# A change to a kernel

A Trainium2 kernel in raw Bass. Each change is traced through the code before it is run; then its result is given, and at the end why.

## The inputs

The reference program's inputs, by name, type and shape:

~~~text
x: float32 [8, 256, 256]
ctx_2048: float32 [8, 77, 512]
mask_BxS2_ik0: int32 [8, 77]
mask_BxS2_if0: int32 [8, 77]
L0_xattn_b: float32 [1]
L0_ffn_gate_w: float32 [256, 8]
L0_ffn_Wg: float32 [8, 256, 704]
L0_ffn_Wu: float32 [8, 256, 704]
L0_ffn_Wd: float32 [8, 704, 256]
L0_ffn_Sg: float32 [256, 352]
L0_ffn_Su: float32 [256, 352]
L0_ffn_Sd: float32 [352, 256]
L1_xattn_W_in: float32 [256, 256]
L1_xattn_b_in: float32 [256]
L1_xattn_g_res: float32 [256]
L1_xattn_g_init: float32 [512]
L1_ffn_gate_w: float32 [32, 256]
L1_ffn_e_bias: float32 [32]
L1_ffn_up_w: float32 [32, 128, 256]
L1_ffn_down_w: float32 [32, 256, 128]
L1_ffn_shared_up_w: float32 [512, 256]
L1_ffn_shared_down_w: float32 [256, 512]
~~~

## The kernel

This version passes the check below. Parts that the changes do not touch are left out, as marked.

~~~python
from contextlib import ExitStack
import numpy as np
import concourse.bass as bass
from concourse import mybir
F32 = mybir.dt.float32
F32R = mybir.dt.float32r
BF16 = mybir.dt.bfloat16
I32 = mybir.dt.int32
U32 = mybir.dt.uint32
ALU = mybir.AluOpType
ACT = mybir.ActivationFunctionType
AX = mybir.AxisListType
P = 128
B, S, D = 8, 256, 256
NT = B * S // P
NG = NT // 4
KV = 77
NH, DH = 8, 32
E0, I0, IS0 = 8, 704, 352
E1 = 32
NBLK = NT * 2 + E0 - 1
WE = 4 * I0 + 6 * D
WSH = 4 * IS0 + 3 * D
C1 = 36
SC = 4
RING = 3 * SC
EARLY = 12
LATE = NT - EARLY
LAG = 2
EPS = 1e-5
RSQ_MAGIC = 1597463007.0
CI = 0
CL = CI + P
CT = CL + 77
CT2 = CT + 77
CIO = CT2 + 512
CTC = CIO + NBLK
CJ = CTC + 2
CS1 = CJ + 1
CTR = CS1 + 32
CIM = CTR + P
CLO = CIM + 16
NC_ = CLO + 64
def shape_constants():
    c = np.zeros((P, NC_), np.float32)
    c[:, CI:CI + P] = np.eye(P, dtype=np.float32)
    eps = np.float32(0.001)
    dt = -np.log(-np.expm1(-eps), dtype=np.float32)
    a = np.exp(-dt, dtype=np.float32)
    b = np.exp(-eps, dtype=np.float32)
    j = np.arange(KV)
    gap = j[None, :] - j[:, None]
    low = np.where(gap >= 0, np.float64(a) ** np.maximum(gap, 0), 0.0) * np.float64(b)
    c[:KV, CL:CL + KV] = np.where(low < 1e-37, 0.0, low)
    c[:KV, CT:CT + KV] = gap >= 0
    t = np.arange(S)
    for k in range(2):
        c[:, CT2 + k * S:CT2 + (k + 1) * S] = (np.arange(P)[:, None] + k * P) <= t[None, :]
# ... lines 59 to 68 left out
class Queue:
    def __init__(self, sem):
        self.sem, self.count, self.items, self.met = sem, 0, [], {}
    def __call__(self, fn, *after, sig=True):
        for w in after:
            if w is None:
                continue
            sem, value = w
            if self.met.get(sem.name, 0) < value:
                self.met[sem.name] = value
                self.items.append((None, sem, value))
        self.items.append((fn, self.sem if sig else None, 1))
        if sig:
            self.count += 1
        return (self.sem, self.count)
    def wait(self, w):
        sem, value = w
        if self.met.get(sem.name, 0) < value:
            self.met[sem.name] = value
            self.items.append((None, sem, value))
    def dma(self, fn, sem, value, *after):
        self(fn, *after, sig=False)
        self.items[-1] = (fn, sem, 16)
        return (sem, value)
    def issue(self, eng):
        for fn, sem, value in self.items:
            if fn is None:
                eng.wait_ge(sem, value)
            else:
                ins = fn(eng)
                if sem is not None:
                    ins.then_inc(sem, value)
def build(nc, x, ctxt, mask, plT, b0, gate0, w0, w0s, winT, b_in, g_res, g_init, gate1, e_bias, w1, consts, out):
    xd = x.rearrange("b (s p) d -> p (b s) d", p=P)
    od = out.rearrange("b (s p) d -> p (b s) d", p=P)
    DX = nc.dram_tensor("sorted_x", (NBLK * P, D), F32).ap()
    DY = nc.dram_tensor("sorted_y", (NBLK * P, D), F32).ap()
    DS = nc.dram_tensor("patches", (2, KV + 1, B * D), F32).ap()
    with ExitStack() as st:
        def alloc(st, name, shape, dt=F32):
            return st.enter_context(nc.sbuf_tensor(name, shape, dt))
        def sb(name, shape, dt=F32):
            return alloc(st, name, shape, dt)
        def sem(name):
            return st.enter_context(nc.semaphore(name))
        pe, act, dve, pool, sp = (Queue(sem("s_" + n)) for n in ("pe", "act", "dve", "pool", "sp"))
        X = sb("X", [P, NT, D])
        CC = sb("CC", [P, NC_])
        IDB = sb("IDB", [P, P], BF16)
        TRB = sb("TRB", [P, P], BF16)
        ONB = sb("ONB", [P, P], BF16)
        EB = sb("EB", [P, 32])
        B0 = sb("B0", [P, 1])
        G0 = sb("G0", [P, 2, 8])
        G1 = sb("G1", [P, 2, 32])
        G1H = sb("G1H", [P, 2, 32], F32R)
        G1L = sb("G1L", [P, 2, 32], F32R)
        GR = sb("GR", [P, 2])
        BNS = sb("BNS", [P, 4, 6])
        MV = sb("MV", [P, NT, 2])
        VE = sb("VE", [P, NT])
        RS = sb("RS", [P, NT])
        RT = sb("RT", [P, NT])
        RI = sb("RI", [P, NT], I32)
        RI2 = sb("RI2", [P, NT], I32)
        R2 = sb("R2", [P, NT])
        XT = sb("XT", [P, 2, 2, P])
        XTR = sb("XTR", [P, 2, 2, P])
        M8 = sb("M8", [P, 8])
        RD = sb("RD", [P, 8])
        PR = sb("PR", [P, 4, NT])
        SLOT = sb("SLOT", [P, 2, NT], U32)
        TAB = sb("TAB", [1, NBLK], I32)
        PB = st.enter_context(nc.psum_tensor("PB", [P, 8, 512], F32))
        s_x = [sem(f"s_x{i}") for i in range(NG)]
        s_in = {n: sem("s_in_" + n) for n in ("cc", "b0", "ctx0", "ctx1", "mask", "pl", "sm", "gi", "bin", "win", "ws", "w5", "w4", "dp")}
        s_w = [sem(f"s_w{i}") for i in range(4)]
        s_st = [sem(f"s_st{i}") for i in range(2)]
        s_xs = [sem(f"s_xs{i}") for i in range(3)]
        s_zero, s_spill, s_out = (sem(n) for n in ("s_zero", "s_spill", "s_out"))
        s_sc = [sem(f"s_sc{i}") for i in range(NG)]
        s_ga = [sem(f"s_ga{i}") for i in range(4)]
        ident = CC[:, CI:CI + P]
        one = ExitStack()
        BIG = alloc(one, "BIG", [P, E0, WE])
        WS = alloc(one, "WS", [P, WSH])
        WK = alloc(one, "WK", [P, 5152])
        ROOM = BIG[:, 5:8, :].rearrange("p e c -> p (e c)")
        CX = ROOM[0:KV, 0:4096].rearrange("k (b d) -> k b d", b=B)
        A = ROOM[:, 4096:8320]
        DPA = ROOM[0:KV + 1, 8320:10368].rearrange("k (b d) -> k b d", b=B)
        SELA = ROOM[0:KV + 1, 10368:12416]
        MB = ROOM[:, 12416:13032]
        SS = WK[:, 0:2 * NH * KV].rearrange("p (a h k) -> p a h k", a=2, h=NH)
        PT = WK[0:KV, 1232:2256]
        OT = WK[:, 2256:2512].rearrange("p (h d) -> p h d", h=NH)
        KB = WK[:, 2512:3744].rearrange("p (b c h k) -> p b c h k", b=2, c=2, h=4)
        VA = WK[0:KV, 3744:4272].rearrange("k (b h d) -> k b h d", b=2, h=NH)
        XN = WK[:, 4272:4784].rearrange("p (a d) -> p a d", a=2)
        GI = ROOM[0:KV, 13032:13056]
        MI = WK[:, 0:B * KV].bitcast(I32)
        XNA = BIG[:, 4, 0:NT * D].rearrange("p (t d) -> p t d", t=NT)
        PLT = WK[0:KV, 4784:4792]
        PLI = WK[0:KV, 4792:4800].bitcast(I32)
        GI = WK[0:KV, 4800:5056]
        def load(name, k, dst, src, q=sp, *after):
            return q.dma(lambda e: e.dma_start(dst, src), s_in[name], 16 * k, *after)
        t_x = [sp.dma(lambda e: e.dma_start(X[:, 0:4, :], xd[:, 0:4, :]), s_x[0], 16)] + [None] * (NG - 1)
        t_cc = load("cc", 1, CC[:], consts)
        cxd = ctxt.rearrange("b k d -> k b d")
        t_mask = load("mask", 1, MI, mask.rearrange("b k -> (b k)").partition_broadcast(P), act)
        t_b0 = load("b0", 1, B0[:], b0.partition_broadcast(P))
        t_cx = [load("ctx0", 1, CX[:, 0:2, :], cxd[:, 0:2, :], act), load("ctx1", 1, CX[:, 2:B, :], cxd[:, 2:B, :], act)]
        t_pl = load("pl", 1, PLI, plT, act)
        t_gi = load("gi", 1, GI, g_init[0:D].partition_broadcast(KV), act)
        for g in range(1, NG):
            t_x[g] = sp.dma(lambda e, g=g: e.dma_start(X[:, 4 * g:4 * g + 4, :], xd[:, 4 * g:4 * g + 4, :]), s_x[g], 16)
        load("sm", 1, EB[:], e_bias.partition_broadcast(P))
        load("sm", 2, GR[:], g_res)
# ... lines 188 to 190 left out
        t_bin = load("bin", 1, DPA[KV:KV + 1, :, :], b_in.unsqueeze(0).unsqueeze(0).broadcast_to([1, B, D]))
        t_wsh = load("ws", 1, WS[:], w0s)
        t_w = [sp.dma(lambda e, j=j: e.dma_start(BIG[:, j, :], w0[j]), s_w[j], 16) for j in range(4)]
        def whole(steps):
            while True:
                try:
                    next(steps)
                except StopIteration as end:
                    return end.value
        def rsqrt_steps(v, y, *after):
            n, m = v.shape[-1], v.shape[0]
            ri, ri2, rt = RI[0:m, 0:n], RI2[0:m, 0:n], RT[0:m, 0:n]
            t = dve(lambda e: e.tensor_scalar(ri, v.bitcast(I32), 1, None, ALU.logical_shift_right), *after)
            yield 0
            t = dve(lambda e: e.tensor_scalar(ri2, ri, -1.0, RSQ_MAGIC, ALU.mult, ALU.add), t)
            for k in range(3):
                y0 = ri2.bitcast(F32) if k == 0 else y
                yield 0
                t = dve(lambda e, y0=y0: e.scalar_tensor_tensor(rt, y0, -0.5, y0, ALU.mult, ALU.mult), t)
                yield 0
                t = dve(lambda e: e.tensor_tensor(rt, rt, v, ALU.mult), t)
                yield 0
                t = dve(lambda e, y0=y0: e.scalar_tensor_tensor(y, rt, 1.5, y0, ALU.add, ALU.mult), t)
            return t
        def rsqrt(v, y, *after):
            return whole(rsqrt_steps(v, y, *after))
# ... lines 217 to 225 left out
        def stats(tile, *after):
            k = len(bn) % 4
            t = dve(lambda e: e.bn_stats(BNS[:, k, :], X[:, tile, :]), *after, bn[-4] if len(bn) > 3 else None)
            bn.append(dve(lambda e: e.bn_aggr(MV[:, tile, :], BNS[:, k, :]), t))
            return bn[-1]
        def rstd_of(a, b, *after):
            t = dve(lambda e: e.tensor_scalar(VE[:, a:b], MV[:, a:b, 1], EPS, None, ALU.add), *after)
            return rsqrt(VE[:, a:b], RS[:, a:b], t)
        T_RS = {}
        def first_norm(g):
            t = None
            for i in range(4 * g, 4 * g + 4):
                t = stats(i, t_x[g], t)
            t = rstd_of(4 * g, 4 * g + 4, t)
            T_RS[g] = dve(lambda e: e.tensor_scalar(R2[:, 4 * g:4 * g + 4], RS[:, 4 * g:4 * g + 4],
                                                    float(DH) ** -0.5, None, ALU.mult), t)
        PLB = A[0:KV, 256:256 + B * P].rearrange("k (b p) -> k b p", b=B)
        ROW = A[:, 1280:1280 + B * KV].rearrange("p (u k) -> p u k", u=2)
        HIT = A[:, 1900:1900 + B * KV].rearrange("p (u k) -> p u k", u=2)
        MK = A[:, 2520:2536].rearrange("p (k b) -> p k b", k=2)
        MKB = A[:, 2540:2540 + 16 * KV].rearrange("p (k b j) -> p k b j", k=2, b=B)
        CS = A[0:KV, 3780:3780 + 6 * B].rearrange("k (b s) -> k b s", b=B)
        CM = A[0:KV, 3830:3830 + 2 * B].rearrange("k (b s) -> k b s", b=B)
        CV = A[0:KV, 3850:3858]
        CR = A[0:KV, 3860:3868]
        F = {}
        def job_row(u):
            if u == 0:
                t = dve(lambda e: e.tensor_copy(PLT, PLI), t_pl)
                F["plb"] = dve(lambda e: e.tensor_copy(PLB, PLT.unsqueeze(2).broadcast_to([KV, B, P])), t, t_z)
            for b in range(4):
                t = pe(lambda e, b=b: e.matmul(PB[:, 7, b * KV:(b + 1) * KV], PLB[:, 4 * u + b, :],
                                               CC[0:KV, CT:CT + KV], start=True, stop=True), F["plb"], t_cc,
                       F.get("b7"))
            F["b7"] = dve(lambda e: e.tensor_scalar(ROW[:, u, :], PB[:, 7, 0:4 * KV], -1.0, None, ALU.add), t)
        def job_neg():
            t = dve(lambda e: e.tensor_scalar(HIT, ROW, 0.0, float(S), ALU.is_lt, ALU.mult), F["b7"])
            F["row"] = dve(lambda e: e.tensor_tensor(ROW, ROW, HIT, ALU.add), t)
        def job_mark(k):
            t = dve(lambda e: e.tensor_scalar(HIT, ROW, CC[:, CTC + k:CTC + k + 1], None, ALU.is_equal), F["row"])
            t = dve(lambda e: e.tensor_reduce(MK[:, k, :], HIT.rearrange("p u (b k) -> p (u b) k", k=KV), AX.X,
                                              ALU.max), t)
            F["mk"] = dve(lambda e: e.tensor_copy(MKB[:, k, :, :], MK[:, k, :].unsqueeze(2).broadcast_to([P, B, KV])), t)
            if k == 1:
                F["one"] = dve(lambda e: e.memset(SELA, 1.0))
        def job_cnt(q):
            for b in (2 * q, 2 * q + 1):
                for k in range(2):
                    t = pe(lambda e, b=b, k=k: e.matmul(
                        PB[0:KV, 7, (b % 2) * S:(b % 2 + 1) * S], MKB[:, k, b, :],
                        CC[:, CT2 + k * S:CT2 + (k + 1) * S], start=(k == 0), stop=(k == 1)), F["mk"], F["b7"])
            s = SELA[0:KV, q * 512:(q + 1) * 512]
            F["b7"] = dve(lambda e: e.tensor_scalar(s, PB[0:KV, 7, :], -1.0, 0.0, ALU.add, ALU.max), t, F["one"])
            F["sel"] = dve(lambda e: e.tensor_scalar(s, s, float(KV - 1), CC[0:KV, CJ:CJ + 1],
                                                     ALU.min, ALU.is_equal), F["b7"])
        def job_cstat(q):
            for b in (2 * q, 2 * q + 1):
                t = dve(lambda e, b=b: e.bn_stats(CS[:, b, :], CX[:, b, :]), *t_cx)
                t = dve(lambda e, b=b: e.bn_aggr(CM[:, b, :], CS[:, b, :]), t)
            F["cm"] = t
        def job_crs():
            t = dve(lambda e: e.tensor_tensor(CV, CM[:, :, 0], CM[:, :, 0], ALU.mult), F["cm"])
            t = dve(lambda e: e.tensor_tensor(CV, CV, CM[:, :, 1], ALU.add), t)
            t = dve(lambda e: e.tensor_scalar(CV, CV, EPS, None, ALU.add), t)
            F["cr"] = rsqrt(CV, CR, t)
        HP = A[0:KV, 256:256 + 1024].rearrange("k (q b d) -> k q b d", q=2, b=2)
        def job_hp(q):
            for b in range(2):
                F["hp"] = dve(lambda e, b=b: e.scalar_tensor_tensor(
                    HP[:, q % 2, b, :], CX[:, 2 * q + b, 0:D], CR[:, 2 * q + b:2 * q + b + 1], GI,
                    ALU.mult, ALU.mult), F["cr"], t_gi, F["mk"], F.get(("dp", q - 2)))
        def job_dp(q):
            F[("dp", q)] = pe(lambda e: e.matmul(PB[0:KV, 7, :], CC[0:KV, CL:CL + KV],
                                                 HP[:, q % 2, :, :].rearrange("k b d -> k (b d)"),
                                                 start=True, stop=True), F["hp"], F["b7"])
            F["b7"] = act(lambda e: e.activation(DPA[0:KV, 2 * q:2 * q + 2, :].rearrange("k b d -> k (b d)"),
                                                 PB[0:KV, 7, :], ACT.Copy), F[("dp", q)])
# ... lines 303 to 307 left out
        TK = [{} for _ in range(NT)]
        def tk(i, what):
            return TK[i].get(what) if 0 <= i < NT else None
        def att_keys(b):
            for c in range(2):
                t = pe(lambda e, c=c: e.transpose(PB[:, 0, c * 80:c * 80 + KV], CX[:, b, c * P:(c + 1) * P],
                                                  CC[0:KV, CI:CI + KV]), t_cx[b > 1], t_cc, tk(2 * b - 1, "kb"), F.get(("n2", 0)))
            for j in range(4):
                t2 = act(lambda e, j=j: e.activation(
                    KB[32 * j:32 * j + 32, b % 2, :, j, :],
                    PB[32 * j:32 * j + 32, 0, 0:160].rearrange("p (c k) -> p c k", c=2)[:, :, 0:KV], ACT.Copy),
                    t, t_kb0, tk(2 * b - 3, "L"))
            for i in (2 * b, 2 * b + 1):
                TK[i]["kb"] = F["kb"] = t2
        def att_values(b):
            t3 = pool(lambda e: e.tensor_scalar(
                VA[:, b % 2, :, 0:DH], CX[:, b, D:2 * D].rearrange("k (h d) -> k h d", h=NH), 1.0, 0.0,
                ALU.mult, ALU.add), t_va0, t_cx[b > 1], tk(2 * b - 3, "pv"))
            for i in (2 * b, 2 * b + 1):
                TK[i]["va"] = t3
        def att0(i):
            g = TK[i]
            g["xn"] = dve(lambda e: e.tensor_scalar(XN[:, i % 2, :], X[:, i, :], MV[:, i, 0:1], R2[:, i:i + 1],
                                                    ALU.subtract, ALU.mult), T_RS[i // 4], tk(i - 2, "tq"))
        def att1(i):
            g = TK[i]
            for c in range(2):
                g["tq"] = pe(lambda e, c=c: e.transpose(PB[:, 1, c * P:(c + 1) * P], XN[:, i % 2, c * P:(c + 1) * P],
                                                        ident), g["xn"], tk(i - 1, "xt"), F.get(("n2", 1)))
            g["xt"] = F["xt"] = act(lambda e: e.activation(XT[:, i % 2, :, :].rearrange("p c t -> p (c t)"), PB[:, 1, 0:D],
                                                 ACT.Copy), g["tq"], tk(i - 2, "L"))
            if i % 2 == 0:
                att_keys(i // 2)
# ... lines 341 to 356 left out
        def att2x(i):
            s = SS[:, i % 2, :, :]
            TK[i]["ex"] = act(lambda e: e.activation(s, s, ACT.Exp), TK[i]["s2"])
        def att3(i):
            g = TK[i]
            for h in range(NH):
                g["tp"] = pe(lambda e, h=h: e.transpose(PB[0:KV, 4 + h // 4, (h % 4) * P:(h % 4 + 1) * P],
                                                        SS[:, i % 2, h, :], ident), g["ex"], tk(i - 1, "pt"))
            g["pt"] = act(lambda e: e.activation(PT, PB[0:KV, 4:6, :].rearrange("p u c -> p (u c)"), ACT.Copy),
                          g["tp"], tk(i - 1, "pv"))
# ... lines 367 to 380 left out
        def att5(i):
            TK[i]["st"] = stats(i, TK[i]["o2"])
        T_R2 = {}
        N2 = [{} for _ in range(NT)]
        def n2(i, what):
            return N2[i].get(what) if 0 <= i < NT else None
        def router1(i):
            N2[i]["xn"] = dve(lambda e: e.tensor_scalar(XNA[:, i, :], X[:, i, :], MV[:, i, 0:1], RS[:, i:i + 1],
                                                        ALU.subtract, ALU.mult), T_R2[i // 4])
        def router2(i):
            g, k = N2[i], i % 2
            for c in range(2):
                t = pe(lambda e, c=c: e.transpose(PB[:, k, 256 + c * P:256 + (c + 1) * P],
                                                  XNA[:, i, c * P:(c + 1) * P], ident),
                       g["xn"], F["xt"] if k else F["kb"], n2(i - 2, "xt"))
            g["xt"] = F["n2", k] = act(lambda e: e.activation(XTR[:, k, :, :].rearrange("p c t -> p (c t)"),
                                                              PB[:, k, 256:512], ACT.Copy), t, n2(i - 2, "r"))
        def router3(i):
            for c in range(2):
                N2[i]["r"] = pe(lambda e, c=c: e.matmul(PB[:, 6, 264 + i * 8:264 + (i + 1) * 8], XTR[:, i % 2, c, :],
                                                        G0[:, c, :], start=(c == 0), stop=(c == 1)),
                                N2[i]["xt"], t_sm, F["o1"])
# ... lines 403 to 406 left out
        for n in range(NT + 11):
# ... lines 408 to 421 left out
            if 0 <= n - 4 < NT:
                att5(n - 4)
            if n % 2 == 0 and n < NT:
                att_values(n // 2)
            if n + 1 < NT:
                att0(n + 1)
            if n < len(jobs):
                for f, *a in jobs[n]:
                    f(*a)
            if n % 4 == 3 and 4 <= n < NT + 4:
                T_R2[n // 4 - 1] = rstd_of(n - 7, n - 3, TK[n - 4]["st"])
            if 0 <= n - 8 < NT:
# ... lines 434 to 439 left out
        def bc(ap, n):
            return ap.unsqueeze(len(ap.shape)).broadcast_to([*ap.shape, n])
        def iota(n, m=NT):
            return CC[:, CIO:CIO + n].unsqueeze(1).broadcast_to([P, m, n])
# ... lines 444 to 449 left out
        MM = WK[:, 1536:1600].bitcast(BF16).rearrange("p (t e) -> p t e", t=NT)
        TT = WK[:, 1600:1728].rearrange("p (t e) -> p t e", t=NT)
        NB_ = WK[:, 1728:1736]
        BS = WK[:, 1736:1744]
        BB = WK[:, 1744:1752]
        SF = WK[:, 1752:1784].rearrange("p (k t) -> p k t", k=2)
        T1 = WK[:, 1784:1912]
        T2 = WK[0:1, 1912:1912 + NBLK * 8].rearrange("p (i e) -> p i e", e=8)
        TF = WK[0:1, 2224:2224 + NBLK]
        Z = {}
        def routing():
# ... lines 461 to 482 left out
            PRE = PB[:, 5, 0:128].rearrange("p (t e) -> p t e", t=NT)
# ... lines 484 to 492 left out
            t = dve(lambda e: e.tensor_tensor(TT, PRE, BB.unsqueeze(1).broadcast_to([P, NT, 8]), ALU.add), t)
            for k, a in enumerate((A1, A2)):
                t = dve(lambda e, a=a: e.tensor_tensor(a, a, TT, ALU.mult), t)
                t = dve(lambda e, a=a, k=k: e.tensor_reduce(SF[:, k, :], a, AX.X, ALU.add), t)
# ... lines 497 to 513 left out
            Z["pr"] = dve(lambda e: e.tensor_tensor(PR[:, 1, :], PR[:, 3, :], PR[:, 0, :], ALU.mult), t)
        t_sc = [(s_sc[q], 16 * 8) for q in range(NG)]
        XS = WK[:, 1536:1536 + 768].rearrange("p (a d) -> p a d", a=3)
        SGB = WK[:, 2304:2304 + 704]
        HB = WK[:, 3008:3008 + 1536].rearrange("p (a c) -> p a c", a=2)
        XLATE = WK[:, 4544:5056].rearrange("p (a d) -> p a d", a=2)
        YS = WK[:, 0:512].rearrange("p (a d) -> p a d", a=2)
        HTB = WK[:, 512:512 + 768]
# ... lines 522 to 524 left out
        LB = EARLY + NBLK - 1
        R = [dict() for _ in items]
        def r(n, what):
            return R[n].get(what) if 0 <= n < len(R) else None
        def fetch(n):
            kind, i = items[n]
            if kind == "b":
                R[n]["x"] = sp.dma(lambda e: e.dma_start(XS[:, i % 3, :], DX[i * P:(i + 1) * P, :]), s_xs[i % 3],
                                   16 * (i // 3 + 1), *t_sc, r(n - 3, "tx") if i >= 3 else None, Z["tab"])
            if kind == "s" and i >= EARLY:
                R[n]["x"] = dve(lambda e: e.tensor_scalar(XLATE[:, i % 2, :], X[:, i, :], MV[:, i, 0:1], RS[:, i:i + 1],
                                                          ALU.subtract, ALU.mult), r(n - 2, "tx"), F["hp"])
        def turn_x(n):
            kind, i = items[n]
            src = XS[:, i % 3, :] if kind == "b" else XNA[:, i, :] if i < EARLY else XLATE[:, i % 2, :]
            for c in range(2):
                R[n]["tx"] = pe(lambda e, c=c: e.transpose(PB[:, 6, c * P:(c + 1) * P], src[:, c * P:(c + 1) * P],
                                                           ident), r(n, "x"), r(n - 1, "xt"), Z["lg"])
            R[n]["xt"] = act(lambda e: e.activation(XT[:, n % 2, :, :].rearrange("p c t -> p (c t)"), PB[:, 6, 0:D],
                                                    ACT.Copy), R[n]["tx"], r(n - 2, "up1"))
        def up(n):
            kind, i = items[n]
            if kind == "b":
                if i == 0:
                    for t in (*t_w, Z["tab"]):
# ... lines 550 to 552 left out
                def wsl(a, b):
                    return BIG[:, bass.ds(regs[i], 1), a:b].rearrange("p e c -> p (e c)")
                width, halves = I0, 2
            else:
                def wsl(a, b):
                    return WS[:, a:b]
                width, halves = IS0, 1
            for m in range(2):
                for h in range(halves):
                    for k in range(2):
                        a = (2 * m + k) * width + h * 352
                        R[n]["up%d" % m] = pe(lambda e, m=m, h=h, k=k, a=a: e.matmul(
                            PB[:, 2 * m + h, 0:352], XT[:, n % 2, k, :], wsl(a, a + 352),
                            start=(k == 0), stop=(k == 1)),
                            R[n]["xt"], t_wsh, r(n - 1, "sg") if m == 0 else r(n - 1, "h"))
            w = slice(0, halves)
            R[n]["sg"] = act(lambda e: e.activation(SGB[:, 0:352 * halves].rearrange("p (a c) -> p a c", a=halves),
# ... lines 570 to 574 left out
        def turn_h(n):
            kind, i = items[n]
            nch = 6 if kind == "b" else 3
            for j in range(nch):
                m = 96 if n > LB and j == 2 else P
                R[n]["th"] = pe(lambda e, j=j, m=m: e.transpose(PB[0:m, 4 + j // 4, (j % 4) * P:(j % 4 + 1) * P],
                                                                HB[:, n % 2, j * P:j * P + m], ident),
                                R[n]["h"], r(n - 1, "hta"), r(n - 1, "htb"))
            w = min(nch, 4) * P
            R[n]["hta"] = act(lambda e: e.activation(HTB[:, 0:w], PB[:, 4, 0:w], ACT.Copy), R[n]["th"],
                              r(n - 1, "dn"))
# ... lines 586 to 588 left out
        def down(n):
            kind, i = items[n]
            if kind == "b":
                def wsl(a, b):
                    return BIG[:, bass.ds(regs[i], 1), a:b].rearrange("p e c -> p (e c)")
                base, nch = 4 * I0, 6
            else:
                def wsl(a, b):
                    return WS[:, a:b]
                base, nch = 4 * IS0, 3
            for j in range(nch):
                m = 96 if n > LB and j == 2 else P
                R[n]["dn"] = pe(lambda e, j=j, m=m: e.matmul(PB[:, 7, 0:D], HTB[0:m, j * P:(j + 1) * P],
                                                        wsl(base + j * D, base + (j + 1) * D)[0:m, :],
                                                        start=(j == 0), stop=(j == nch - 1)),
                                R[n]["hta"], r(n, "htb"), r(n - 1, "y"))
            if kind == "s":
                R[n]["y"] = dve(lambda e: e.tensor_tensor(X[:, i, :], X[:, i, :], PB[:, 7, 0:D], ALU.add), R[n]["dn"])
            else:
                R[n]["y"] = dve(lambda e: e.tensor_copy(YS[:, i % 2, :], PB[:, 7, 0:D]), R[n]["dn"],
                                r(n - 2, "ys"), Z["pr"])
                R[n]["ys"] = sp.dma(lambda e: e.dma_start(DY[i * P:(i + 1) * P, :], YS[:, i % 2, :]), s_y2[i % 2],
                                    16 * (i // 2 + 1), R[n]["y"])
        s_y2 = [sem(f"s_y{i}") for i in range(2)]
        regs = {}
        N = len(items)
        w4_cuts = (0, 1024, 2048, 3072, WE)
        def block_iteration(n):
            if n + 3 <= LB:
                fetch(n + 3)
            if LB < n + 2 < N:
                fetch(n + 2)
            if n >= 1:
                turn_h(n - 1)
            if n + 1 < N:
                turn_x(n + 1)
            if n + 1 < EARLY and ((n + 1) % 4 == 3 or n + 2 == EARLY):
                q = (n + 1) // 4
                for p in range(q, NG if n + 2 == EARLY else q + 1):
                    a, b = w4_cuts[p], w4_cuts[p + 1]
                    t = load("w4", p + 1, BIG[:, 4, a:b], w0[4][:, a:b], sp, t_sc[p], R[n + 1]["tx"])
                if n + 2 == EARLY:
                    t_w.append(t)
            if n < N:
                up(n)
# ... lines 634 to 642 left out
        t_ys = [R[LB]["ys"], R[LB - 1]["ys"]]
        one.close()
        XH = sb("XH", [P, 2, NT * P], F32R)
        XL = sb("XL", [P, 2, NT * P], F32R)
        WH = sb("WH", [P, RING, 512], F32R)
        WL = sb("WL", [P, RING, 512], F32R)
        ST = sb("ST", [P, 2, 512])
        HH = sb("HH", [P, 3, 512], F32R)
        HL = sb("HL", [P, 3, 512], F32R)
        DP = sb("DP", [KV + 1, B, D])
        SELT = sb("SELT", [KV + 1, NT * P])
        WIN = sb("WIN", [P, 2, D])
        XQ = sb("XQ", [P, 4, D])
        GY = sb("GY", [P, 4, 2, D])
        XF = sb("XF", [P, 2, 2, P])
        XTW = sb("XTW", [P, 2, 2, P])
        for q_ in (act, dve, pool, sp):
            q_.wait(t_f0)
        SG, HQ, HF = (WK[:, 1024 * k:1024 * k + 1024].rearrange("p (a c) -> p a c", a=2) for k in range(3))
        CT_ = WK[0:96, 3072:4096].bitcast(BF16)
        SCW = WK[:, 4096:5120]
        SEL = WS[0:96, 0:E1 * P // 2].bitcast(BF16)
        SC_ = sb("SC_", [P, 2, 4, 32])
# ... lines 666 to 672 left out
        def stage(c):
            staged[c] = sp.dma(lambda e: e.dma_start(ST[:, c % 2, :], w1[c]), s_st[c % 2], 16 * (c // 2 + 1),
                               *split_done.get(c - 2, ()))
        def split(c, *after):
            th = act(lambda e: e.activation(WH[:, c % RING, :], ST[:, c % 2, :], ACT.Copy), staged[c], *after)
            tl = pool(lambda e: e.tensor_tensor(WL[:, c % RING, :], ST[:, c % 2, :], WH[:, c % RING, :].bitcast(F32),
                                                ALU.subtract), th, *after)
            split_done[c] = (th, tl)
            ready[c] = tl
            if c + 2 < C1:
                stage(c + 2)
        H3 = {}
        BK = {1: (R[LB]["sg"],), 3: (R[LB]["h"],)}
        def bank(i):
            return (1, 3)[i % 2] if i < 4 else 2 + i % 2
        def gather(i):
            for k in range(2):
                t = pool.dma(lambda e, k=k: e.indirect_dma_start(
                    out=GY[:, i % 4, k, :], out_offset=None, in_=DY,
                    in_offset=bass.IndirectOffsetOnAxis(ap=SLOT[:, k, i:i + 1], axis=0)), s_ga[i % 4],
                    16 * (2 * (i // 4) + k + 1), *t_ys, H3.get(("g", i - 4)))
            H3[("y", i)] = t
        def scaled(i, t):
            H3[("q", i)] = dve(lambda e: e.tensor_scalar(XQ[:, i % 4, :], X[:, i, :], MV[:, i, 0:1], RS[:, i:i + 1],
                                                         ALU.subtract, ALU.mult), t, H3.get(("tq", i % 4)))
        def turned(i):
            b = bank(i)
            for c in range(2):
                t = pe(lambda e, c=c: e.transpose(PB[:, b, c * P:(c + 1) * P], XQ[:, i % 4, c * P:(c + 1) * P], ident),
                       H3[("q", i)], *BK.get(b, ()))
            H3[("tq", i % 4)] = t
            return b, t
        def attend(g):
            a, b = 4 * g, 4 * g + 4
            for i in range(a, b):
                t = H3[("y", i)]
                for k in range(2):
                    t = dve(lambda e, i=i, k=k: e.scalar_tensor_tensor(
                        X[:, i, :], GY[:, i % 4, k, :], PR[:, k, i:i + 1], X[:, i, :], ALU.mult, ALU.add), t,
                        H3.get("late"))
                    yield 0
                H3[("g", i)] = t
                t = stats(i, t)
                if i + 4 < NT:
                    gather(i + 4)
                yield int(i % 2 == 1)
            t = dve(lambda e: e.tensor_scalar(VE[:, a:b], MV[:, a:b, 1], 1.0 + EPS, EPS * EPS, ALU.mult, ALU.add), t)
            t = yield from rsqrt_steps(VE[:, a:b], RS[:, a:b], t)
            yield 1
            for i in range(a, b):
                scaled(i, t)
                yield 0
            yield 1
            def turn(i):
                k, t = turned(i)
                H3[("x", i)] = act(lambda e: e.activation(XP(i).rearrange("p c t -> p (c t)"), PB[:, k, 0:D], ACT.Copy),
                                   t, H3.get(("m", i - 4)))
                BK[k] = (H3[("x", i)],)
            def mul(i):
                o, k = PB[:, bank(i), D:2 * D], bank(i)
                for c in range(2):
                    pe(lambda e, c=c: e.matmul(o, XP(i)[:, c, :], WIN[:, c, :], start=(c == 0), stop=False),
                       H3[("x", i)], t_winp, *BK[k])
                t = pe(lambda e: e.matmul(o, SELT[:, i * P:(i + 1) * P], DP[:, i // 2, :], start=False, stop=True),
                       t_dp)
                H3[("m", i)] = t
                t = dve(lambda e: e.tensor_tensor(X[:, i, :], X[:, i, :], o, ALU.add), t)
                BK[k] = (t,)
                return stats(i, t)
            for p in (a, a + 2):
                turn(p)
                turn(p + 1)
                yield 1
                mul(p)
                yield 0
                H3["s"] = mul(p + 1)
                yield 1
        def XP(i):
            return (XTW if i % 4 < 2 else XTR)[:, i % 2, :, :]
        def prep(g):
            a, b = 4 * g, 4 * g + 4
            t = dve(lambda e: e.tensor_scalar(VE[:, a:b], MV[:, a:b, 1], EPS, None, ALU.add), H3["s"])
            t = yield from rsqrt_steps(VE[:, a:b], RS[:, a:b], t)
            yield 1
            for i in range(a, b):
                scaled(i, t)
                yield 0
            yield 1
            def turn(i):
                k, t = turned(i)
                ps = PB[:, k, 0:D].rearrange("p (c t) -> p c t", c=2)
                tf = act(lambda e: e.activation(XF[:, i % 2, :, :], ps, ACT.Copy), t, H3.get(("lo", i - 2)))
                th = act(lambda e: e.activation(XH[:, :, i * P:(i + 1) * P], ps, ACT.Copy), t)
                BK[k] = (tf, th)
                H3[("lo", i)] = pool(lambda e: e.tensor_tensor(XL[:, :, i * P:(i + 1) * P], XF[:, i % 2, :, :],
                                                               XH[:, :, i * P:(i + 1) * P].bitcast(F32),
                                                               ALU.subtract), th)
            def rout(i):
                n, k = 0, bank(i)
                for c in range(2):
                    for x_, w in ((XH, G1H), (XH, G1L), (XL, G1H)):
                        t = pe(lambda e, x_=x_, w=w, c=c, n=n: e.matmul(
                            PB[:, k, 256:288], x_[:, c, i * P:(i + 1) * P], w[:, c, :],
                            start=(n == 0), stop=(n == 5)), H3[("lo", i)], t_gates, *BK[k])
                        n += 1
                H3[("r", g)] = act(lambda e: e.activation(SC_[:, g % 2, i % 4, :], PB[:, k, 256:288], ACT.Sigmoid), t,
                                   H3.get(("comb", g - 2)))
                BK[k] = (H3[("r", g)],)
            turn(a)
            turn(a + 1)
            yield 1
            turn(a + 2)
            turn(a + 3)
            yield 1
            rout(a)
            rout(a + 1)
            yield 1
            rout(a + 2)
            rout(a + 3)
            yield 1
        def route(g):
            def room(at, n):
                return SCW[:, at:at + n].rearrange("p (t e) -> p t e", t=4)
            count = [0]
            def op(fn, *after):
                count[0] += 1
                return dve(fn, *after)
            def pace():
                return int(count[0] % 8 == 0)
# ... lines 802 to 809 left out
            t = op(lambda e: e.tensor_tensor(scb, scr, EB[:].unsqueeze(1).broadcast_to([P, 4, 32]), ALU.add),
                   H3[("r", g)], t_sm, H3.get(("c3", g - 1)))
            yield 0
            for o, a, b_, f in ((w[0], s4[:, :, 0], s4[:, :, 1], ALU.max), (w[1], s4[:, :, 0], s4[:, :, 1], ALU.min),
                                (w[2], s4[:, :, 2], s4[:, :, 3], ALU.max), (w[3], s4[:, :, 2], s4[:, :, 3], ALU.min),
                                (w[4], w[0], w[2], ALU.add), (w[5], w[0], w[1], ALU.add), (w[6], w[2], w[3], ALU.add),
                                (w[5], w[5], w[6], ALU.max), (w[4], w[4], w[5], ALU.max)):
# ... lines 817 to 819 left out
            def top(src, t):
                for i in range(4):
                    t1 = op(lambda e, i=i: e.max(m8[:, i, :], src[:, i, :]), t)
                yield pace()
                for i in range(4):
                    t = op(lambda e, i=i: e.max_index(i8[:, i, :], m8[:, i, :], src[:, i, :]), t1)
                yield pace()
                return op(lambda e: e.tensor_copy(if_, i8), t)
            def chosen(dst, tmp, n, k, t):
                t = op(lambda e: e.tensor_tensor(dst, iota(n, 4), bc(if_[:, :, 0], n), ALU.is_equal), t)
                for j in range(1, k):
                    t = op(lambda e, j=j: e.tensor_tensor(tmp, iota(n, 4), bc(if_[:, :, j], n), ALU.is_equal), t)
                    yield pace()
                    t = op(lambda e: e.tensor_tensor(dst, dst, tmp, ALU.add), t)
                    yield pace()
                return t
            t = yield from top(gs, t)
            t = yield from chosen(w[0].rearrange("p (t e) -> p t e", t=4), w[1].rearrange("p (t e) -> p t e", t=4), 8, 4, t)
            t = op(lambda e: e.tensor_tensor(s4, s4, bc(w[0], 4), ALU.mult), t)
            yield pace()
            t = yield from top(scb, t)
            t = yield from chosen(sm, tmp, 32, 6, t)
            t = op(lambda e: e.tensor_tensor(scb, sm, scr, ALU.mult), t)
            H3[("comb", g)] = t
            yield pace()
            t = op(lambda e: e.tensor_reduce(den, scb, AX.X, ALU.add), t)
# ... lines 846 to 852 left out
            t = op(lambda e: e.tensor_tensor(scb, scb, bc(den, 32), ALU.mult), t)
            yield pace()
            t = op(lambda e: e.tensor_copy(C3[:, :, 0, :], scb), t)
            t = op(lambda e: e.tensor_tensor(tmp, scb, C3[:, :, 0, :], ALU.subtract), t)
            yield pace()
            t = op(lambda e: e.tensor_copy(C3[:, :, 1, :], tmp), t)
            t = op(lambda e: e.tensor_tensor(tmp, tmp, C3[:, :, 1, :], ALU.subtract), t)
            yield pace()
            t = op(lambda e: e.tensor_copy(C3[:, :, 2, :], tmp), t)
            yield 1
            for i in range(4 * g, 4 * g + 4):
                k = 2 + i % 2
                pb = PB[0:96, k, 384:448].bitcast(BF16)
                t2 = pe(lambda e, i=i, pb=pb: e.transpose(pb, C3[:, i % 4, :, :].rearrange("p a e -> p (a e)"),
                                                          IDB[:]), t, *BK.get(k, ()))
                t3 = act(lambda e, i=i, pb=pb: e.activation(CT_[:, i * P:(i + 1) * P], pb, ACT.Copy), t2)
                BK[k] = (t3,)
            H3[("c3", g)] = t2
            H3[("ct", g)] = t3
        def slot(*gens):
            live = [x for x in gens if x is not None]
            while live:
                for x in list(live):
                    if next(x, 1):
                        live.remove(x)
        for i in range(4):
            gather(i)
        stage(0)
        stage(1)
        for k in range(2):
            t_winp = dve(lambda e, k=k: e.tensor_scalar(WIN[:, k, :], WIN[:, k, :], GR[:, k:k + 1], None, ALU.mult),
                         t_win, t_sm)
        def first_group():
            yield from attend(0)
            yield from prep(0)
        after_steps = first_group()
        for n in range(LB + 2, N + 1):
            k = n - LB - 2
            block_iteration(n)
            if k >= 2:
                slot(after_steps)
            splits = range(k * 2 * SC // LATE, min(2 * SC, (k + 1) * 2 * SC // LATE))
            for c in splits:
                split(c)
            down(n - 1)
            if k >= 2:
                slot(after_steps)
        for _ in after_steps:
            pass
        last1 = (R[N - 1]["dn"], R[N - 1]["y"])
        for q_ in (act, dve, pool):
            for t in last1:
                q_.wait(t)
        for t in (R[N - 1]["sg"], R[N - 1]["h"], R[N - 1]["hta"], R[N - 1]["xt"], R[N - 1]["y"], *BK[1], *BK[3]):
            pe.wait(t)
        t_selx = dve(lambda e: e.tensor_copy(SEL.rearrange("k (e c) -> k e c", c=P),
                                             bc(CC[0:96, CS1:CS1 + 32], P)), t_cc)
        supers = [list(range(2 * SC))] + [list(range(c, c + SC)) for c in range(2 * SC, C1, SC)]
        order = [(s0, g, c, c == cs[0], c == cs[-1]) for s0, cs in enumerate(supers) for g in range(NG) for c in cs]
        N1 = len(order)
        rec = [dict() for _ in order]
        drained, chunk_done, ends = [None], {}, {}
        def up1(n):
            s0, g, c, first, last = order[n]
            r_, b, q = c % RING, n % 2, rec[n]
            o = rec[n - 2] if n >= 2 else {}
            cols = slice(g * 512, g * 512 + 512)
            i = 0
            for k in range(2):
                wc = slice(k * P, (k + 1) * P)
                for w, a in ((WH, XH), (WH, XL), (WL, XH)):
                    q["up"] = pe(lambda e, w=w, a=a, k=k, wc=wc, i=i: e.matmul(
                        PB[:, b, :], w[:, r_, wc], a[:, k, cols], start=(i == 0), stop=(i == 5)),
                        ready[c], H3[("lo", 4 * g + 3)], o.get("sg"))
                    i += 1
            if c >= SC:
                q["bc"] = pe(lambda e: e.matmul(PB[:, 4 + b, :], SEL[:, (c - SC) * P:(c - SC + 1) * P],
                                                CT_[:, cols], start=True, stop=True), t_selx, H3[("ct", g)], o.get("q"))
        def mid1(n):
            s0, g, c, first, last = order[n]
            b, q = n % 2, rec[n]
            o = rec[n - 2] if n >= 2 else {}
            q["sg"] = act(lambda e: e.activation(SG[:, b, :], PB[:, b, :], ACT.Relu),
                          q["up"], o.get("q"), o.get("h"))
            if c >= SC:
                q["q"] = dve(lambda e: e.tensor_tensor(HQ[:, b, :], SG[:, b, :], PB[:, 4 + b, :], ALU.mult),
                             q["sg"], q["bc"])
                q["h"] = dve(lambda e: e.tensor_tensor(HF[:, b, :], HQ[:, b, :], SG[:, b, :], ALU.mult),
                             q["q"], o.get("hh"), o.get("hl"))
            else:
                q["h"] = dve(lambda e: e.tensor_tensor(HF[:, b, :], SG[:, b, :], SG[:, b, :], ALU.mult),
                             q["sg"], o.get("hh"), o.get("hl"))
        def halve1(n):
            b, r3, q = n % 2, n % 3, rec[n]
            o3 = rec[n - 3] if n >= 3 else {}
            q["hh"] = act(lambda e: e.activation(HH[:, r3, :], HF[:, b, :], ACT.Copy), q["h"], o3.get("dn"))
            q["hl"] = pool(lambda e: e.tensor_tensor(HL[:, r3, :], HF[:, b, :], HH[:, r3, :].bitcast(F32),
                                                     ALU.subtract), q["hh"])
        def down1(n):
            s0, g, c, first, last = order[n]
            r3, q, r_ = n % 3, rec[n], c % RING
            for t4 in range(4):
                for i, (h, w) in enumerate(((HH, WH), (HH, WL), (HL, WH))):
                    q["dn"] = pe(lambda e, h=h, w=w, i=i, t4=t4: e.matmul(
                        PB[:, 6 + t4 // 2, (t4 % 2) * D:(t4 % 2 + 1) * D],
                        h[:, r3, t4 * P:(t4 + 1) * P], w[:, r_, 256:512],
                        start=(first and i == 0 and t4 % 2 == 0), stop=(last and i == 2),
                        skip_group_check=True), q["hl"], drained[0] if first else None)
            chunk_done[c] = q["dn"]
            if last:
                xs = X[:, 4 * g:4 * g + 4, :]
                drained[0] = ends[g] = dve(lambda e: e.tensor_tensor(
                    xs, PB[:, 6:8, :].rearrange("p a (t d) -> p (a t) d", t=2), xs, ALU.add), q["dn"])
        after_steps = route_steps = None
        todo = []
        for n in range(N1 + LAG):
            first_super = n < 2 * SC * NG
            if n < N1:
                s0, g, c, first, last = order[n]
                if g == 0 and first and s0 + 1 < len(supers):
                    todo.extend(supers[s0 + 1])
                if todo and (n % 8 == 5 if s0 == 0 else n % 4 == 1):
                    cc = todo.pop(0)
                    split(cc, chunk_done.get(cc - RING))
                if s0 == 0 and first:
                    if after_steps is not None:
                        for _ in after_steps:
                            pass
                    after_steps = None
                    if g + 1 < NG:
                        after_steps = (lambda g: (y for f in (attend, prep) for y in f(g)))(g + 1)
                    route_steps = route(g)
                if s0 == 0 and c == SC:
                    for _ in route_steps:
                        pass
                    route_steps = None
                up1(n)
                mid1(n)
                if s0 == 0:
                    slot(after_steps, route_steps)
            if 1 <= n < N1 + 1:
                halve1(n - 1)
            if n >= LAG:
                down1(n - LAG)
            if n < N1 and s0 == 0:
                slot(after_steps, route_steps)
        for g in range(NG):
            sp.dma(lambda e, g=g: e.dma_start(od[:, 4 * g:4 * g + 4, :], X[:, 4 * g:4 * g + 4, :]), s_out,
                   16 * (g + 1), ends[g])
        with nc.Block() as block:
            @block.tensor
            def _(e):
                pe.issue(e)
            @block.vector
            def _(e):
                dve.issue(e)
            @block.scalar
            def _(e):
                act.issue(e)
            @block.gpsimd
            def _(e):
                pool.issue(e)
            @block.sync
            def _(e):
                sp.issue(e)
                e.wait_ge(s_out, 16 * NG)
def rows(a):
    return np.moveaxis(a.reshape(*a.shape[:-2], 2, P, a.shape[-1]), -3, -2).reshape(*a.shape[:-2], P, -1)
def weights_l0(i):
    d = np.asarray(i["L0_ffn_Wd"])
    d = np.concatenate([d, np.zeros((E0, 6 * P - I0, D), np.float32)], 1).reshape(E0, 6, P, D)
    w = [rows(np.asarray(i["L0_ffn_Wg"])), rows(np.asarray(i["L0_ffn_Wu"])), d.transpose(0, 2, 1, 3).reshape(E0, P, -1)]
    s = np.asarray(i["L0_ffn_Sd"])
    s = np.concatenate([s, np.zeros((3 * P - IS0, D), np.float32)], 0).reshape(3, P, D).transpose(1, 0, 2)
    ws = [rows(np.asarray(i["L0_ffn_Sg"])), rows(np.asarray(i["L0_ffn_Su"])), s.reshape(P, -1)]
    return np.concatenate(w, 2), np.concatenate(ws, 1)
def chunks_l1(i):
    u = np.concatenate([np.asarray(i["L1_ffn_shared_up_w"]), np.asarray(i["L1_ffn_up_w"]).reshape(E1 * P, D)], 0)
    d = np.concatenate([np.asarray(i["L1_ffn_shared_down_w"]).T,
                        np.asarray(i["L1_ffn_down_w"]).transpose(0, 2, 1).reshape(E1 * P, D)], 0)
    u = u.T.reshape(2, P, C1, P).transpose(2, 1, 0, 3).reshape(C1, P, 2 * P)
    return np.ascontiguousarray(np.concatenate([u, d.reshape(C1, P, D)], 2))
def kernel(**inputs):
    import concourse.bacc as _bacc
    from concourse import mybir as _mybir
    from concourse.bass_utils import run_bass_kernel_spmd as _run
    i = {k: np.asarray(v) for k, v in inputs.items()}
    def split_rows(a):
        return np.ascontiguousarray(a.reshape(2, P, -1).transpose(1, 0, 2))
# ... lines 1042 to 1052 left out
    for name, a in given.items():
        a = np.ascontiguousarray(a)
        arrays[f"in_{name}"] = a
        args.append(nc.dram_tensor(f"in_{name}", a.shape, _mybir.dt.from_np(a.dtype), kind="ExternalInput").ap())
    args.append(nc.dram_tensor("out_x", (B, S, D), _mybir.dt.float32, kind="ExternalOutput").ap())
# ... lines 1058 to 1061 left out
~~~

## The check

Each version is built for the chip and then run in the instruction-level simulator with its race detector on. The run must end, and the outputs must be finite and agree with the reference within bounds. A version can fail by a data race, a semaphore race, a deadlock, NaN or inf, wrong values, a read of memory that it has not written, or a refusal by the build. The simulator fills memory that was never written with NaN and refuses most reads of bytes that still belong to an earlier tile. The race detector takes semaphore waits and drains, with what follows from them, as order. Queue order serves between TensorE's matmuls and transposes, except in the row-tile case below; on another engine it does not order a compute instruction's write after an earlier compute instruction's read, whatever the distance. It also counts as data races, when nothing orders them, two engines on one PSUM bank and 32-partition quadrant, reads included; two matmuls from different row tiles of one tiling mode into one bank and quadrant; and two Pool instructions in which different Q7 cores both read or both write the same 16 partitions, the cores being counted from each operand's start partition. A wait on an engine's compute instruction covers its earlier compute instructions. Most reads of SBUF or PSUM bytes last written under another tensor's name are refused, padding included.

## Change 1, to the kernel above

~~~diff
--- before.py
+++ after.py
@@ -23,7 +23,8 @@
 WSH = 4 * IS0 + 3 * D
 C1 = 36
 SC = 4
-RING = 3 * SC
+FIRST = 3 * SC
+RING = 4 * SC
 EARLY = 12
 LATE = NT - EARLY
 LAG = 2
@@ -702,7 +703,7 @@
                        H3[("q", i)], *BK.get(b, ()))
             H3[("tq", i % 4)] = t
             return b, t
-        def attend(g):
+        def combine(g):
             a, b = 4 * g, 4 * g + 4
             for i in range(a, b):
                 t = H3[("y", i)]
@@ -716,7 +717,11 @@
                 if i + 4 < NT:
                     gather(i + 4)
                 yield int(i % 2 == 1)
-            t = dve(lambda e: e.tensor_scalar(VE[:, a:b], MV[:, a:b, 1], 1.0 + EPS, EPS * EPS, ALU.mult, ALU.add), t)
+            H3[("cs", g)] = t
+        def attend(g):
+            a, b = 4 * g, 4 * g + 4
+            t = dve(lambda e: e.tensor_scalar(VE[:, a:b], MV[:, a:b, 1], 1.0 + EPS, EPS * EPS, ALU.mult, ALU.add),
+                    H3[("cs", g)])
             t = yield from rsqrt_steps(VE[:, a:b], RS[:, a:b], t)
             yield 1
             for i in range(a, b):
@@ -882,10 +887,28 @@
         for k in range(2):
             t_winp = dve(lambda e, k=k: e.tensor_scalar(WIN[:, k, :], WIN[:, k, :], GR[:, k:k + 1], None, ALU.mult),
                          t_win, t_sm)
-        def first_group():
-            yield from attend(0)
-            yield from prep(0)
-        after_steps = first_group()
+        done = set()
+        def prepare():
+            yield from combine(0)
+            for g in range(NG):
+                yield from attend(g)
+                if g + 1 < NG and g:
+                    yield from combine(g + 1)
+                yield from prep(g)
+                if g == 0:
+                    done.add(("s", g))
+                    yield from combine(1)
+                done.add(("s", g))
+        def routes():
+            for g in range(NG):
+                while ("s", g) not in done:
+                    yield 1
+                yield from route(g)
+                done.add(("e", g))
+        def until(what, *gens):
+            while what not in done:
+                slot(*gens)
+        after_steps, route_steps = prepare(), routes()
         for n in range(LB + 2, N + 1):
             k = n - LB - 2
             block_iteration(n)
@@ -897,8 +920,7 @@
             down(n - 1)
             if k >= 2:
                 slot(after_steps)
-        for _ in after_steps:
-            pass
+        until(("s", 0), after_steps)
         last1 = (R[N - 1]["dn"], R[N - 1]["y"])
         for q_ in (act, dve, pool):
             for t in last1:
@@ -907,13 +929,17 @@
             pe.wait(t)
         t_selx = dve(lambda e: e.tensor_copy(SEL.rearrange("k (e c) -> k e c", c=P),
                                              bc(CC[0:96, CS1:CS1 + 32], P)), t_cc)
-        supers = [list(range(2 * SC))] + [list(range(c, c + SC)) for c in range(2 * SC, C1, SC)]
-        order = [(s0, g, c, c == cs[0], c == cs[-1]) for s0, cs in enumerate(supers) for g in range(NG) for c in cs]
+        shared, routed = list(range(SC)), list(range(SC, FIRST))
+        segments = [(0, k, g, shared if k == "s" else routed)
+                    for k, g in (("s", 0), ("s", 1), ("e", 0), ("s", 2), ("e", 1), ("s", 3), ("e", 2), ("e", 3))]
+        for c0 in range(FIRST, C1, SC):
+            segments += [(1 + (c0 - FIRST) // SC, "e", g, list(range(c0, c0 + SC))) for g in range(NG)]
+        order = [(s0, k, g, c, c == cs[0], c == cs[-1]) for s0, k, g, cs in segments for c in cs]
         N1 = len(order)
         rec = [dict() for _ in order]
         drained, chunk_done, ends = [None], {}, {}
         def up1(n):
-            s0, g, c, first, last = order[n]
+            s0, kind, g, c, first, last = order[n]
             r_, b, q = c % RING, n % 2, rec[n]
             o = rec[n - 2] if n >= 2 else {}
             cols = slice(g * 512, g * 512 + 512)
@@ -929,7 +955,7 @@
                 q["bc"] = pe(lambda e: e.matmul(PB[:, 4 + b, :], SEL[:, (c - SC) * P:(c - SC + 1) * P],
                                                 CT_[:, cols], start=True, stop=True), t_selx, H3[("ct", g)], o.get("q"))
         def mid1(n):
-            s0, g, c, first, last = order[n]
+            s0, kind, g, c, first, last = order[n]
             b, q = n % 2, rec[n]
             o = rec[n - 2] if n >= 2 else {}
             q["sg"] = act(lambda e: e.activation(SG[:, b, :], PB[:, b, :], ACT.Relu),
@@ -949,7 +975,7 @@
             q["hl"] = pool(lambda e: e.tensor_tensor(HL[:, r3, :], HF[:, b, :], HH[:, r3, :].bitcast(F32),
                                                      ALU.subtract), q["hh"])
         def down1(n):
-            s0, g, c, first, last = order[n]
+            s0, kind, g, c, first, last = order[n]
             r3, q, r_ = n % 3, rec[n], c % RING
             for t4 in range(4):
                 for i, (h, w) in enumerate(((HH, WH), (HH, WL), (HL, WH))):
@@ -963,29 +989,16 @@
                 xs = X[:, 4 * g:4 * g + 4, :]
                 drained[0] = ends[g] = dve(lambda e: e.tensor_tensor(
                     xs, PB[:, 6:8, :].rearrange("p a (t d) -> p (a t) d", t=2), xs, ALU.add), q["dn"])
-        after_steps = route_steps = None
-        todo = []
+        todo = list(range(2 * SC, C1))
         for n in range(N1 + LAG):
-            first_super = n < 2 * SC * NG
             if n < N1:
-                s0, g, c, first, last = order[n]
-                if g == 0 and first and s0 + 1 < len(supers):
-                    todo.extend(supers[s0 + 1])
-                if todo and (n % 8 == 5 if s0 == 0 else n % 4 == 1):
-                    cc = todo.pop(0)
+                s0, kind, g, c, first, last = order[n]
+                cc = todo[0] if todo else C1
+                if (cc < FIRST or (cc < min(C1, FIRST + SC * (s0 + 1)) and n % 4 == 1)):
+                    todo.pop(0)
                     split(cc, chunk_done.get(cc - RING))
                 if s0 == 0 and first:
-                    if after_steps is not None:
-                        for _ in after_steps:
-                            pass
-                    after_steps = None
-                    if g + 1 < NG:
-                        after_steps = (lambda g: (y for f in (attend, prep) for y in f(g)))(g + 1)
-                    route_steps = route(g)
-                if s0 == 0 and c == SC:
-                    for _ in route_steps:
-                        pass
-                    route_steps = None
+                    until((kind, g), after_steps, route_steps)
                 up1(n)
                 mid1(n)
                 if s0 == 0:
~~~

### Trace

1. The diff, hunk by hunk.
- Constants: adds `FIRST = 12`; `RING` goes from 12 to 16, which sizes `WH` and `WL` (`[P, RING, 512]`, F32R) and sets the slot `c % RING`.
- `attend` is cut in two: `combine(g)` holds the gather sums into `X`, `stats` and `gather(i + 4)`; `attend(g)` starts by waiting on `H3[("cs", g)]`.
- `first_group` gives way to `prepare`, `routes`, `until` and `done`: emission order on `X`, `MV`, `RS`, `GY`, banks 1 to 3, `SCW`, `SC_`.
- The drain loop after the late blocks becomes `until(("s", 0), after_steps)`.
- `order` is built from `segments`: chunks 0 to 3 ("s") and 4 to 11 ("e") per group, then six supers of four chunks from 12; banks 6:8 are drained twice per group in super 0.
- `up1`, `mid1`, `down1`: tuple unpacking only.
- Main loop: new `todo` and `split` schedule; `until((kind, g), ...)` replaces the per-group generators.

2. Does the larger ring fit in SBUF? `WH` and `WL` each grow by 4 × 512 × 4 = 8192 bytes, 16384 together, so the total is formed, in bytes per partition.

`one.close()` frees `BIG`, `WS`, `WK`, yet `WK` and `WS` are used afterwards (`SG, HQ, HF`, `SEL`), so their addresses matter. With `WE` = 2816 + 1536 = 4352, `BIG` is 8 × 4352 × 4 = 139264; `WS` is (1408 + 768) × 4 = 8704; `WK` is 5152 × 4 = 20608. They were allocated in that order, so `WS` starts 139264 bytes after `BIG` if the allocator packs them.

Printed tensors allocated after the close: `XH` 16384, `XL` 16384, `WH` and `WL` 24576 each at `RING` 12, `ST` 4096, `HH` 6144, `HL` 6144, `DP` 8192, `SELT` 8192, `WIN` 2048, `XQ` 4096, `GY` 8192, `XF` 2048, `XTW` 2048, `SC_` 1024. Running sum: 32768, 81920, 86016, 98304, 114688, 116736, 120832, 129024, 131072, 133120, 134144. That is 5120 below the size of `BIG`, so the old set lies inside the room of `BIG` and leaves `WS` and `WK` alone. Lines 666 to 672 are left out and may add more.

3. The same sum at `RING` 16 is 150528, which is 11264 above 139264. Is it a refusal? The earlier phase held 139264 + 8704 + 20608 = 168576 bytes above the same base and was built, so 150528 fits in the memory. No lack of space follows from the printed lines.

4. Where do the tensors land? Offsets from the base of `BIG`: `XH` 0, `XL` 16384, `WH` 32768, `WL` 65536, `ST` 98304, `HH` 102400, `HL` 108544, `DP` 114688, `SELT` 122880, `WIN` 131072, `XQ` 133120, `GY` 137216 to 145408, `XF` 145408 to 147456, `XTW` 147456 to 149504, `SC_` 149504 to 150528. `WS` covers 139264 to 147968 and `WK` begins at 147968. So `GY` slot 0 (2048 bytes, to 139264) is just clear, `GY` slots 1 to 3 lie on `WS` columns 0 to 1536, `XF` on the rest of `WS`, `XTW` on the end of `WS` and the start of `WK`, `SC_` on `WK` columns 384 to 640. The Trainium skill does not say how the allocator places tensors; the placement is inferred from the stack-like release and from the 5120-byte margin of step 2.

5. Is `WS` still live when `GY` is written? `for i in range(4): gather(i)` is emitted before the loop `for n in range(LB + 2, N + 1)`. Each `indirect_dma_start(out=GY[:, i % 4, k, :], ...)` waits on `*t_ys`, on `H3.get(("g", i - 4))` (None for i below 4) and, through `q_.wait(t_f0)`, on an unprinted token. `NBLK` = 39, `LB` = 50; the items after `LB` are the `LATE` = 4 shared tiles, whose `up` and `down` read `WS[:, a:b]` on TensorE. The loop runs `block_iteration(52)` onward and `down(51)` onward, all emitted after the gathers.

6. Can those reads be ordered before the gathers? `t_ys` are the stores of items 50 and 49, and `t_f0` exists at line 660, before the late matmuls are queued, so neither covers `up(52)`. `gather(1)` overwrites `WS` columns 0 to 512, which `up` reads with `a = (2 * m + k) * width`, that is columns 0 to 352 for m = 0, k = 0. `gather(3)`, k = 1, covers columns 1280 to 1536, reaching into the down weights that begin at 1408 and that `down(51)` reads.

7. Is the write ordered before the reads? `up(52)` waits on `R[n]["xt"]`, `t_wsh` and `r(n - 1, "sg")` or `"h"`; `down(51)` on `hta`, `htb`, `r(n - 1, "y")`. The first wait on `s_ga` is in `combine(0)`, reached by `slot(after_steps)` only when k ≥ 2, at n = 54. No chain joins the gather DMAs to the matmuls at n = 52 and 53. The pair is unordered in both directions. A gather landing after a `WS` read is a write racing an earlier read; a gather landing first makes the next matmul read bytes last written under the name `GY`, with nothing ordering that read after the write. The gathers start once both stores of `t_ys` complete, while TensorE, needing only `y` of item 50, proceeds with late items that read `WS` with no edge to the Pool queue. `up(51)`, emitted before the close, is covered only if `t_f0` reaches it, which is not printed.

8. The remaining places, briefly. Splits: chunks 8 to 11 are split at n = 0 to 3 and first used at n = 12; chunks 12 to 15 at n = 5, 9, 13, 17 into fresh slots. Super 1 starts at n = 48; chunk 16 is split at n = 49 and waits on `chunk_done.get(0)`, set at n = 34, and chunk 20 waits on chunk 4, last emitted at n = 42. The ring closes. `combine(1)` is emitted after `prep(0)` has read `RS[:, 0:4]`; for g = 1, `combine(2)` writes `MV` of tiles 8 to 11 while `prep(1)` uses tiles 4 to 7 and `H3["s"]` of `attend(1)`. `done.add(("s", 0))` is reached without a yield, so the first steps of `combine(1)` are emitted in the same call; `H3[("y", 4)]` exists from `combine(0)`. `until(("e", 0))` at n = 8 ends because ("s", 0) is done. In `prep`, the wait `H3.get(("comb", g - 2))` in `rout` needs route g − 2 emitted first: `prep(2)` may be emitted from n = 4 on, while `route(0)` advances since n = 0; lines of `route` are left out, so this stays open and lies far later.

9. Weighing. The overlap of `GY` with the live `WS` is the first fault, met at the first four gathers. The DMAs carry a fixed latency of about 2 µs, by the Trainium skill's "DMA: Bandwidth & Descriptors", behind the store completions, so TensorE has very likely read `WS` in `up(51)` or `up(52)` before a gather writes, and that write is then reported against the earlier read. The forecast is a data race on the bytes shared by `GY` and `WS`.

Verdict before the run: it fails with a data race (chance of passing: 9 in 100).

### Result

The version failed with a data race.

~~~text
RaceCondition: Single-core race (core 0)
WRITE(GY) without proper synchronization with prior op READ(WS) which is PE instruction #1461, but this WRITE is only synchronized with PE instructions through #1455. The current op is SDMA packets on SWDGE queue 0 (qPoolDynamic) engines 0,1,2,3,4,5,6,7,8,9,10,11,12,13,14,15 (#34 on engine 0).
Prior Instruction I-5577 :  PE Matmult wait:S[s_act]>=257 out=[dt.float32@PB_set:[[4096, 128], [1, 352]]] in=[dt.float32@WS_set:[[2176, 128], [1, 352]], dt.float32@XT_set:[[512, 128], [1, 128]]] start_tensor_calc=True stop_tensor_calc=False tile_size=(128, 128) tile_position=(0, 0)  update:S[s_pe]++1
Current Instruction I-13499 :  PL DMACopy out=[dt.float32@GY_set+512:[[2048, 128], [1, 256]]] in=[dt.float32@sorted_y_set:[[256, 4992], [1, 256]], dt.uint32@SLOT_set+1:[[32, 128], [1, 1]], R[Pool_last_index_13497]] queue=qPoolDynamic mode=Copy oob_is_err=True cce_op=AluOpType.bypass single_packet=False ant_dge_precooked=False  update:S[s_ga1]+=16
~~~

## Trying a fix

Steps 2 to 5 found it: `RING` 16 makes the later set 150528 bytes against `BIG`'s 139264. `GY_set+512` is the slot that `gather(1)` writes, at `WS` column 0, while matmul #1461 reads columns 0 to 352; the gather is ordered only through #1455. `GY`, `XF`, `XTW`, `SC_` need separate room.

~~~diff
--- before.py
+++ after.py
@@ -141,4 +141,8 @@
         SLOT = sb("SLOT", [P, 2, NT], U32)
         TAB = sb("TAB", [1, NBLK], I32)
+        GY = sb("GY", [P, 4, 2, D])
+        XF = sb("XF", [P, 2, 2, P])
+        XTW = sb("XTW", [P, 2, 2, P])
+        SC_ = sb("SC_", [P, 2, 4, 32])
         PB = st.enter_context(nc.psum_tensor("PB", [P, 8, 512], F32))
         s_x = [sem(f"s_x{i}") for i in range(NG)]
@@ -655,7 +659,4 @@
         WIN = sb("WIN", [P, 2, D])
         XQ = sb("XQ", [P, 4, D])
-        GY = sb("GY", [P, 4, 2, D])
-        XF = sb("XF", [P, 2, 2, P])
-        XTW = sb("XTW", [P, 2, 2, P])
         for q_ in (act, dve, pool, sp):
             q_.wait(t_f0)
@@ -664,5 +665,4 @@
         SCW = WK[:, 4096:5120]
         SEL = WS[0:96, 0:E1 * P // 2].bitcast(BF16)
-        SC_ = sb("SC_", [P, 2, 4, 32])
         load("dp", 1, DP[:].rearrange("k b d -> k (b d)"), DS[0], sp)
         load("dp", 2, SELT[:], DS[1], sp)
~~~

The four tensors take 13312 bytes of their own ahead of `BIG`, and the rest after `one.close()` is 137216 bytes, 2048 below the start of `WS`. The first phase totals about 209700 bytes per partition, against about 212992 usable. The risks are a tighter allocator limit, a left-out allocation above 2048 bytes, or a fault in the new order of `prepare` and `routes`; the printed waits there appear to hold, so a pass is likely. Chance of passing: 77 in 100.

The patched version passed the check.

The run confirms that room of their own for `GY`, `XF`, `XTW` and `SC_` closes the reported race, and that the allocator takes the larger first phase; the patched version was not run on a chip. The patch cures the fault: it adds no wait and keeps the whole change. It gives up 13312 bytes for the whole kernel. No run tested `XF`, `XTW` or `SC_` alone. A wait of the gathers on the late matmuls was not tried, and by the printed code it would not be enough. `SEL` lies in `WS` columns 0 to 2048, where `GY` slots 1 to 3 and `XF` fell, and `SG` lies in `WK` columns 0 to 1024, where `SC_` and most of `XTW` fell.

## Why change 1 failed

The rule behind the message: a DMA's write must be ordered, by waits or drains and what follows from them, after every earlier TensorE read of the same bytes. After `one.close()` the kernel still uses `WS` and `WK`, and no wait kept the gathers behind the late matmuls. Before the change space alone protected them: the printed later tensors ended 5120 bytes short of `WS`.

A chip could be harmed (not run): by the code, gathered rows can replace weights that late `up` and `down` matmuls still read, and the Trainium skill's "Trainium Architecture — The Big Picture" calls unsynchronised access to shared memory a real hazard.

The trace in hindsight. Step 4 decided it by placing `GY` slot 1 on `WS`; step 6 named the gather and the columns. Step 4 guessed packed placement, which the message confirms. Steps 2, 5 and 7 rested on left-out lines (further allocations, `items`, `t_f0`).

Step 8 is false in "`chunk_done.get(0)`, set at n = 34". Chunk 0 last runs at n = 28, so `down1` sets it at n = 30; the ring still closes.

Settled: the read came first, and the race was reported. The racing read is likely in `up(52)`. `up(51)` is likely covered, as order reaches #1455. Step 7's "covered only if `t_f0` reaches it" is likely false: `R[LB]["ys"]` follows `down(50)` through `y`, and if the left-out loop emits `down(50)` after `up(51)`, as the printed loop emits `down(n - 1)` after `block_iteration(n)`, then `t_ys` alone covers it. Step 9 should then not have named `up(51)` as a possible racing read. The `("comb", g - 2)` wait stands unchanged in the patched version, where the simulator reported nothing.

To carry over. When a change enlarges or adds a tensor allocated after a scope is closed, list the tensors of that scope that are still used, add up the new offsets in bytes, and check whether any new tensor now reaches them. Where one does, check whether the old uses of the shared bytes are all ordered before the new ones; if they are not, order them by a wait or give one of them other room, and if the old tensor is used again while the new one still holds data, give one of them other room.
